# Reworked schedule at the start and end of the softmax tail: gather order, load pacing, last-chunk order and PSUM banks for the log-sum rows

A Trainium2 kernel in raw Bass, reviewed for correctness before it was run.

## The reference

~~~python
import numpy as np
import jax
import jax.numpy as jnp
def _softmax(x, axis=-1):
    return jax.nn.softmax(x, axis=axis)
def _gelu(x):
    return jax.nn.gelu(x, approximate=True)
def _silu(x):
    return jax.nn.silu(x)
def _sigmoid(x):
    return jax.nn.sigmoid(x)
def _layernorm(x, axis=-1, eps=1e-05):
    m = jnp.mean(x, axis=axis, keepdims=True)
    v = jnp.var(x, axis=axis, keepdims=True)
    return (x - m) / jnp.sqrt(v + eps)
def _scatter_add(tgt, idx, src, axis=0):
    return tgt.at[idx].add(src)
def _segment_sum(src, seg, n):
    return jax.ops.segment_sum(src, seg, n)
kernel_name = 'mk_gnn_resnorm_d1_gnn_r8_ec00a8'
def setup_inputs(seed: int=0):
    np.random.seed(seed)
    _w = jnp.asarray
    def _rec_inputs():
        import jax
        import jax.numpy as jnp
        _gk = jax.random.key(seed)
        x = -0.000202 + 1 * jax.random.normal(jax.random.fold_in(_gk, 1), (6250, 128), jnp.float32)
        src = jax.random.randint(jax.random.fold_in(_gk, 2), (200000,), 0, 6250, jnp.int32)
        dst = jnp.minimum((6250 * jax.random.uniform(jax.random.fold_in(_gk, 3), (200000,)) ** 2.0).astype(jnp.int32), 49999)
        _o = jnp.argsort(dst, stable=True)
        src = src[_o]
        dst = dst[_o]
        edge_attr_128 = -4.21973e-05 + 0.999841 * jax.random.normal(jax.random.fold_in(_gk, 12), (200000, 128), jnp.float32)
        return (x, src, dst, edge_attr_128)
    x, src, dst, edge_attr_128 = _rec_inputs()
    def _L0_gnn_setup():
        import jax, jax.numpy as jnp
        import numpy as np
        EPS = 1e-05
        def layer_norm(x, g, b):
            m = x.mean(-1, keepdims=True)
            v = ((x - m) ** 2).mean(-1, keepdims=True)
            return (x - m) * jax.lax.rsqrt(v + EPS) * g + b
        H, N, E, F = (8, 6250, 75000, 128)
        D = F // H
        key = jax.random.key(seed)
        ks = jax.random.split(key, 16)
        f32 = jnp.float32
        sF = 1.0 / np.sqrt(F)
        s2D = 1.0 / np.sqrt(2 * D)
        sD = 1.0 / np.sqrt(D)
        inp = {'x_node': jax.random.normal(ks[0], (N, F), f32), 'x_edge': jax.random.normal(ks[1], (E, F), f32), 'src': jax.random.randint(ks[2], (E,), 0, N, jnp.int32), 'dst': jax.random.randint(ks[3], (E,), 0, N, jnp.int32), 'Wq': jax.random.normal(ks[4], (H, F, D), f32) * sF, 'Wk': jax.random.normal(ks[5], (H, F, D), f32) * sF, 'Wv': jax.random.normal(ks[6], (H, F, D), f32) * sF, 'Wke': jax.random.normal(ks[7], (H, F, D), f32) * sF, 'Wve': jax.random.normal(ks[8], (H, F, D), f32) * sF, 'gq': jnp.ones((H, D), f32), 'bq': jnp.zeros((H, D), f32), 'gk': jnp.ones((H, D), f32), 'bk': jnp.zeros((H, D), f32), 'gv': jnp.ones((H, D), f32), 'bv': jnp.zeros((H, D), f32), 'gke': jnp.ones((H, D), f32), 'bke': jnp.zeros((H, D), f32), 'gve': jnp.ones((H, D), f32), 'bve': jnp.zeros((H, D), f32), 'relk_W': jax.random.normal(ks[9], (2 * D, D), f32) * s2D, 'relk_b': jnp.zeros((D,), f32), 'relk_g': jnp.ones((D,), f32), 'relk_beta': jnp.zeros((D,), f32), 'relv_W': jax.random.normal(ks[10], (2 * D, D), f32) * s2D, 'relv_b': jnp.zeros((D,), f32), 'relv_g': jnp.ones((D,), f32), 'relv_beta': jnp.zeros((D,), f32), 'z_W': jax.random.normal(ks[11], (D, D), f32) * sD, 'z_b': jnp.zeros((D,), f32), 'z_g': jnp.ones((D,), f32), 'z_beta': jnp.zeros((D,), f32)}
        return inp
    _L0_gnn_all = _L0_gnn_setup()
    _L0_gnn_in = {k: v for k, v in _L0_gnn_all.items() if k in ('Wq', 'Wk', 'Wv', 'Wke', 'Wve', 'gq', 'bq', 'gk', 'bk', 'gv', 'bv', 'gke', 'bke', 'gve', 'bve', 'relk_W', 'relk_b', 'relk_g', 'relk_beta', 'relv_W', 'relv_b', 'relv_g', 'relv_beta', 'z_W', 'z_b', 'z_g', 'z_beta')}
    del _L0_gnn_all
    return {'x': x, 'src': src, 'dst': dst, 'edge_attr_128': edge_attr_128, 'L0_gnn_Wq': _L0_gnn_in['Wq'], 'L0_gnn_Wk': _L0_gnn_in['Wk'], 'L0_gnn_Wv': _L0_gnn_in['Wv'], 'L0_gnn_Wke': _L0_gnn_in['Wke'], 'L0_gnn_Wve': _L0_gnn_in['Wve'], 'L0_gnn_gq': _L0_gnn_in['gq'], 'L0_gnn_bq': _L0_gnn_in['bq'], 'L0_gnn_gk': _L0_gnn_in['gk'], 'L0_gnn_bk': _L0_gnn_in['bk'], 'L0_gnn_gv': _L0_gnn_in['gv'], 'L0_gnn_bv': _L0_gnn_in['bv'], 'L0_gnn_gke': _L0_gnn_in['gke'], 'L0_gnn_bke': _L0_gnn_in['bke'], 'L0_gnn_gve': _L0_gnn_in['gve'], 'L0_gnn_bve': _L0_gnn_in['bve'], 'L0_gnn_relk_W': _L0_gnn_in['relk_W'], 'L0_gnn_relk_b': _L0_gnn_in['relk_b'], 'L0_gnn_relk_g': _L0_gnn_in['relk_g'], 'L0_gnn_relk_beta': _L0_gnn_in['relk_beta'], 'L0_gnn_relv_W': _L0_gnn_in['relv_W'], 'L0_gnn_relv_b': _L0_gnn_in['relv_b'], 'L0_gnn_relv_g': _L0_gnn_in['relv_g'], 'L0_gnn_relv_beta': _L0_gnn_in['relv_beta'], 'L0_gnn_z_W': _L0_gnn_in['z_W'], 'L0_gnn_z_b': _L0_gnn_in['z_b'], 'L0_gnn_z_g': _L0_gnn_in['z_g'], 'L0_gnn_z_beta': _L0_gnn_in['z_beta']}
def reference(x, src, dst, edge_attr_128, L0_gnn_Wq, L0_gnn_Wk, L0_gnn_Wv, L0_gnn_Wke, L0_gnn_Wve, L0_gnn_gq, L0_gnn_bq, L0_gnn_gk, L0_gnn_bk, L0_gnn_gv, L0_gnn_bv, L0_gnn_gke, L0_gnn_bke, L0_gnn_gve, L0_gnn_bve, L0_gnn_relk_W, L0_gnn_relk_b, L0_gnn_relk_g, L0_gnn_relk_beta, L0_gnn_relv_W, L0_gnn_relv_b, L0_gnn_relv_g, L0_gnn_relv_beta, L0_gnn_z_W, L0_gnn_z_b, L0_gnn_z_g, L0_gnn_z_beta):
    import jax
    import jax.numpy as jnp
    def _L0_gnn_ref(x_node, x_edge, Wq, Wk, Wv, Wke, Wve, gq, bq, gk, bk, gv, bv, gke, bke, gve, bve, relk_W, relk_b, relk_g, relk_beta, relv_W, relv_b, relv_g, relv_beta, z_W, z_b, z_g, z_beta, src, dst):
        import jax, jax.numpy as jnp
        import numpy as np
        EPS = 1e-05
        def layer_norm(x, g, b):
            m = x.mean(-1, keepdims=True)
            v = ((x - m) ** 2).mean(-1, keepdims=True)
            return (x - m) * jax.lax.rsqrt(v + EPS) * g + b
        N = x_node.shape[0]
        q = layer_norm(jnp.einsum('nf,hfd->hnd', x_node, Wq), gq[:, None, :], bq[:, None, :])
        k = layer_norm(jnp.einsum('nf,hfd->hnd', x_node, Wk), gk[:, None, :], bk[:, None, :])
        v = layer_norm(jnp.einsum('nf,hfd->hnd', x_node, Wv), gv[:, None, :], bv[:, None, :])
        ke = layer_norm(jnp.einsum('ef,hfd->hed', x_edge, Wke), gke[:, None, :], bke[:, None, :])
        ve = layer_norm(jnp.einsum('ef,hfd->hed', x_edge, Wve), gve[:, None, :], bve[:, None, :])
        rel_k = layer_norm(jnp.concatenate([ke, k[:, src]], -1) @ relk_W + relk_b, relk_g, relk_beta)
        qk = jnp.sum(q[:, dst] * rel_k, -1) / 4.0
        qkT = qk.T
        m = jax.ops.segment_max(qkT, dst, num_segments=N)
        se = jax.ops.segment_sum(jnp.exp(qkT - m[dst]), dst, num_segments=N)
        lse = jnp.log(se) + m
        rel_v = layer_norm(jnp.concatenate([ve, v[:, src]], -1) @ relv_W + relv_b, relv_g, relv_beta)
        logw = qk - lse.T[:, dst]
        h = jnp.transpose(logw[..., None] * rel_v, (1, 0, 2))
        agg = jax.ops.segment_sum(h, dst, num_segments=N)
        z = jax.nn.relu(agg @ z_W + z_b)
        z = layer_norm(z, z_g, z_beta)
        return z.reshape(N, -1)
    x = _layernorm(x + _L0_gnn_ref(x, edge_attr_128, L0_gnn_Wq, L0_gnn_Wk, L0_gnn_Wv, L0_gnn_Wke, L0_gnn_Wve, L0_gnn_gq, L0_gnn_bq, L0_gnn_gk, L0_gnn_bk, L0_gnn_gv, L0_gnn_bv, L0_gnn_gke, L0_gnn_bke, L0_gnn_gve, L0_gnn_bve, L0_gnn_relk_W, L0_gnn_relk_b, L0_gnn_relk_g, L0_gnn_relk_beta, L0_gnn_relv_W, L0_gnn_relv_b, L0_gnn_relv_g, L0_gnn_relv_beta, L0_gnn_z_W, L0_gnn_z_b, L0_gnn_z_g, L0_gnn_z_beta, src, dst), axis=-1)
    return x
_drawn_inputs = setup_inputs
def setup_inputs(seed=0):
    import zlib
    import numpy as np
    out = dict(_drawn_inputs(seed))
    spreads = {'L0_gnn_gq': (1.0, 0.569),
     'L0_gnn_bq': (0.0, 0.436),
     'L0_gnn_gk': (1.0, 0.6),
     'L0_gnn_bk': (0.0, 0.8),
     'L0_gnn_gv': (1.0, 0.2),
     'L0_gnn_bv': (0.0, 0.1),
     'L0_gnn_gke': (1.0, 0.6),
     'L0_gnn_bke': (0.0, 0.8),
     'L0_gnn_gve': (1.0, 0.2),
     'L0_gnn_bve': (0.0, 0.1),
     'L0_gnn_relk_b': (0.0, 0.8),
     'L0_gnn_relk_g': (1.0, 0.2),
     'L0_gnn_relk_beta': (0.0, 2.0),
     'L0_gnn_relv_b': (0.0, 0.1),
     'L0_gnn_relv_g': (1.0, 0.2),
     'L0_gnn_relv_beta': (0.0, 0.1),
     'L0_gnn_z_b': (0.0, 0.8),
     'L0_gnn_z_g': (1.0, 0.2),
     'L0_gnn_z_beta': (0.0, 0.1)}
    factors = {}
    for name, (base, spread) in spreads.items():
        noise = np.random.default_rng([zlib.crc32(name.encode()), seed]).standard_normal(out[name].shape)
        drawn = base * np.exp(spread * noise) if base else spread * noise
        out[name] = jnp.asarray(drawn.astype(out[name].dtype))
    for name, factor in factors.items():
        out[name] = (out[name] * factor).astype(out[name].dtype)
    return out
~~~

## The kernel before

This version passed the check below.

Parts that the change does not touch are left out, as marked.

~~~python
import numpy as np
import concourse.bass as bass
from concourse import mybir
from contextlib import ExitStack
P = 128
N, E, F, H, D = 6250, 200000, 128, 8, 16
C = D - 1
HC = H * C
TILES = 4
GE = TILES * P
GROUPS = -(-E // GE)
KT = -(-E // (P * P))
ROWS = KT * P
KF_P = E // ROWS
FULL_T = E // P
PART_E = E - FULL_T * P
BLOCKS = -(-N // P)
NODES = BLOCKS * P
LAST = N - (BLOCKS - 1) * P
EPS = 1e-5
AW = H * (2 * C + 1)
CHUNKS = P // H
CT = -(-(-(-E // P)) // CHUNKS)
CE = CT * P
PLACES = CHUNKS * CE
BIG = 1.0e30
FAR = 8000
OUT_RANK = 256.0
ZERO_ROW = GROUPS * GE
SUM_ROWS = ZERO_ROW + P + ROWS
QROWS = N + P
BATCH = 3
BE = BATCH * GE
BATCHES = -(-GROUPS // BATCH)
FEAT_PAD = BATCHES * BE - E
NW = 3 * HC + F + 2 * HC
FB = 4
ONES = 0x3F803F80
UNROLL = 12
PEEL = 25
STORE_LAG = 12
CB = P // CHUNKS
CODE_SETS = -(-BLOCKS // CB)
FIRSTS_AT = 385
NSUB = 14
SUB = CE // NSUB
PARTS = [(0, 1), (1, 2), (2, 4), (4, 8), (8, 11), (11, NSUB)]
HALF = KT * P
CHAIN_AT = GROUPS + 3
ROWS_AT = GROUPS + 7
CHAIN_SETS = [(0, 0), (0, 4), (HALF, 0), (HALF, 4), (0, 8), (HALF, 8)]
CHAIN_PARTS = [(0, 8), (8, 12), (12, KT)]
ZG = 1
ALU_MULT, ALU_ADD = mybir.AluOpType.mult, mybir.AluOpType.add
def edge_attention(nc, a, out):
    f32, bf16, i32, u32 = mybir.dt.float32, mybir.dt.bfloat16, mybir.dt.int32, mybir.dt.uint32
    ctx = ExitStack()
    with ctx:
        def sb(name, shape, dt=f32):
            return ctx.enter_context(nc.sbuf_tensor(name, shape, dt))
        def dram(name, shape, dt=f32):
            return nc.dram_tensor(name, shape, dt, kind="Internal").ap()
# ... lines 63 to 73 left out
        banks = ctx.enter_context(nc.psum_tensor("banks", [P, 8, 512], f32))
# ... lines 75 to 92 left out
        def sb_mid(name, shape, dt=f32):
            return mid.enter_context(nc.sbuf_tensor(name, shape, dt))
# ... lines 95 to 103 left out
        def sb_late(name, shape, dt=f32):
            return ctx.enter_context(nc.sbuf_tensor(name, shape, dt, side="right"))
# ... lines 106 to 144 left out
class Phase:
    def __init__(self, nc):
        self.nc, self.scope, self.sems = nc, ExitStack(), []
    def sb(self, name, shape, dt=mybir.dt.float32):
        return self.scope.enter_context(self.nc.sbuf_tensor(name, shape, dt))
    def sem(self, name):
        self.sems.append(self.nc.alloc_semaphore(name=name))
# ... lines 152 to 156 left out
def start(nc, a, t):
    f32, bf16, i32, u32 = mybir.dt.float32, mybir.dt.bfloat16, mybir.dt.int32, mybir.dt.uint32
    ALU, ACT, AX = mybir.AluOpType, mybir.ActivationFunctionType, mybir.AxisListType
# ... lines 160 to 162 left out
    PAIRS = BLOCKS // 2
    NP = PAIRS + 1
    assert BLOCKS % 2 == 1
    SLOTS = 4
    SETS = -(-BLOCKS // SLOTS)
    PICKS = [(0, 16), (16, 34), (34, BLOCKS)]
    XR = 4
    SETS_AT = 12
    SET_AT = {c: [k for k in range(SETS) if min(9 * k // 8, SETS_AT) == c] for c in range(SETS_AT + 1)}
    LB_AT = SETS_AT
    FEAT_AT, FRESH_AT, KEY_AT = 16, 18, 20
    RANK_AT = 1
    ZEROS_AT = 15
# ... lines 176 to 312 left out
    EDGES, CONSTS, MASKS = 13, 27 + C, 8
    SMALLS = 5 + 2 + 2 + 10 + 3
# ... lines 315 to 321 left out
    lbn_ps, pre_ps = bank[7][:, 0:BLOCKS], bank[7][:, P:P + 2 * BLOCKS]
    def picked(b0, b1):
        w = 2 * KT + 1
        return bank[3 + PICKS.index((b0, b1)) % 2][:, 0:(b1 - b0) * w].rearrange("p (b c) -> p b c", c=w)
# ... lines 326 to 329 left out
    with nc.allow_non_contiguous_dma(reason="small weight and index layouts"), nc.Block(no_gpsimd_drain=True) as block:
        @block.sync
        def _(sp):
# ... lines 333 to 336 left out
            LOW = 96
# ... lines 338 to 491 left out
        ALL_MASKS = MASKS + 4
        @block.vector
        def _(dve):
# ... lines 495 to 564 left out
            def tiles_of(i):
# ... lines 566 to 571 left out
                link(v.tensor_tensor(out=t_f[:, b0:b1], in0=t_f[:, b0:b1], in1=picked(b0, b1)[:, :, 2 * KT], op=ALU.add))
                v.tensor_copy(out=t_i[:, b0:b1], in_=t_f[:, b0:b1]).then_inc(s_t, 1)
            dve.wait_ge(s_car, 1)
            link(v.tensor_scalar(out=key_f[:, 0, :], in0=loc[:, 0, :], scalar1=car_ps[:, 0:1], scalar2=None, op0=ALU.add))
# ... lines 576 to 743 left out
        def _(act):
# ... lines 745 to 778 left out
            sc_.activation(t["w_node"][:, 0:HC], bank[5][:, 0:HC], ACT.Copy).then_inc(s_wev, 1)
            sc_.activation(by_head(t["w_node"][:, HC:3 * HC]), halves(bank[5][:, HC:3 * HC]), ACT.Copy).then_inc(s_wev, 1)
            sc_.activation(t["w_node"][:, 3 * HC:3 * HC + F], bank[5][:, 3 * HC:3 * HC + F], ACT.Copy).then_inc(s_wev, 1)
            sc_.activation(by_head(t["w_node"][:, 3 * HC + F:NW]), halves(bank[6][:, 0:2 * HC]), ACT.Copy).then_inc(s_wev, 1)
            sc_.activation(by_head(t["table_bias"][:]), halves(bank[6][:, 2 * HC:4 * HC]), ACT.Copy).then_inc(s_wev, 1)
            sc_.activation(t["q_bias"][:], bank[2][:, P:2 * P], ACT.Copy).then_inc(s_wev, 1)
            sc_.activation(t["zfold"][:], bank[2][:, 2 * P:3 * P], ACT.Copy).then_inc(s_wev, 1)
            sc_.activation(by_head(t["w_edge"][:, 0:2 * HC]), halves(bank[7][:, 0:2 * HC]), ACT.Copy).then_inc(s_wev, 1)
            sc_.activation(by_head(t["w_edge"][:, 2 * HC:4 * HC]), halves(bank[7][:, 2 * HC:4 * HC]), ACT.Copy).then_inc(s_wev, 1)
            for c in range(NP + 5):
                n = c - 2
# ... lines 790 to 930 left out
def edges(nc, a, t):
    f32, bf16, i32, u32 = mybir.dt.float32, mybir.dt.bfloat16, mybir.dt.int32, mybir.dt.uint32
    ALU, ACT, AX = mybir.AluOpType, mybir.ActivationFunctionType, mybir.AxisListType
# ... lines 934 to 936 left out
    EA, QR, RR, PR, HR, OR, AG, ZR, WR = 4, 6, 3, 6, 6, 6, 4, 3, 4
# ... lines 938 to 988 left out
    SET_G = P // TILES
# ... lines 990 to 1005 left out
    passed = {n: nc.alloc_semaphore(name=n) for n in ("firsts_low", "firsts_mid", "firsts_high", "chains_loaded", "chain_T", "chain_T_copied", "chain_summed",
                                                      "chain_back", "chain_back_copied")}
    passed.update({f"x_piece{i}": nc.alloc_semaphore(name=f"x_piece{i}") for i in range(len(PARTS))})
# ... lines 1009 to 1019 left out
    with nc.Block(no_gpsimd_drain=True) as block:
        @block.sync
        def _(sp):
            r_used = sp.alloc_register("sp_used")
            r_w = [sp.alloc_register(f"sp_first_rank{j}") for j in range(TILES)]
            def load_firsts(kk):
                g0, g1 = kk * SET_G, min((kk + 1) * SET_G, GROUPS)
                sp.dma_start(firsts[0:(g1 - g0) * TILES, kk, :], first_rows[g0:g1, 0, :, :]).then_inc(s_fl if kk < 8 else s_fm if kk < KT - 1 else s_fh, 16)
            qk_rows = t["qk_d"].rearrange("h (c e) -> (h c) e", e=CE)
            flags = t["fresh_d"].rearrange("(c e) -> c e", e=CE)
            fresh = t["fresh_room"][:].bitcast(bf16)
            def load_piece(k):
# ... lines 1032 to 1034 left out
                sp.wait_ge(s_qst[(b - 1) % 2], 16 * ((b - 1) // 2 + 1))
                sp.dma_start(t["x"][:, a0 * SUB:a1 * SUB], qk_rows[:, a0 * SUB:a1 * SUB]).then_inc(s_x[k], 16)
                sp.dma_start(fresh[:, a0 * SUB:a1 * SUB], flags[:, a0 * SUB:a1 * SUB].unsqueeze(0).to_broadcast([H, CHUNKS, (a1 - a0) * SUB])).then_inc(s_x[k], 16)
            def body(c, i, loop):
                if is_group(c, loop):
# ... lines 1040 to 1077 left out
                if not loop and (0 <= kk < KT - 2 or c == (KT - 1) * SET_G + STORE_LAG + 1):
                    kk = min(kk, KT - 2)
                    if kk in (0, KT - 2):
                        for k in range(AG):
                            sp.wait_ge(s_sst[k], 16 * len(range(k, (kk + 1 if kk else KT - 2) * SET_G, AG)))
                    load_firsts(kk)
                if not loop and c == ROWS_AT:
# ... lines 1085 to 1102 left out
        def _(pe):
# ... lines 1104 to 1136 left out
            def body(c, i, loop):
                if is_group(c, loop):
                    n, k = UNROLL * i + c, c % EA
                    pe.wait_ge(s_ea[k], 16 * use(c, i, EA) if loop or c < GROUPS - 1 else 16 * use(c, i, EA) + 16)
                    if loop or c >= 1:
                        pe.wait_ge(s_eat, n)
# ... lines 1143 to 1149 left out
                if is_batch_end(x, loop):
                    n, ng = UNROLL * i + x, groups_in(x, loop)
                    x0 = x - (ng - 1)
                    pe.wait_ge(s_qk, n + 1)
                    pe.wait_ge(s_eat, UNROLL * i + c + 1 if is_group(c, loop) else GROUPS)
                    if not is_group(c, loop):
                        pe.wait_ge(s_oht, min(c - 4, GROUPS))
# ... lines 1157 to 1187 left out
                if is_group(x, loop):
                    n, kb = UNROLL * i + x, (x // BATCH) % FB
                    pe.wait_ge(s_ft[kb], 32 * (i + (x // BATCH) // FB + 1))
                    pe.wait_ge(s_eat, UNROLL * i + c + 1 if is_group(c, loop) else GROUPS)
                    if not is_group(c, loop):
                        pe.wait_ge(s_oht, n)
# ... lines 1194 to 1311 left out
        def _(pool):
            g = nc.gpsimd
            g.iota(thr_i, pattern=[[CE, CHUNKS + 1]], base=0, channel_multiplier=0).then_inc(s_k, 1)
            g.iota(p_i[:, 0:1], pattern=[[0, 1]], base=0, channel_multiplier=1).then_inc(s_k, 1)
            g.iota(c_i, pattern=[[0, CB], [1, CHUNKS]], base=0, channel_multiplier=0).then_inc(s_k, 1)
# ... lines 1317 to 1445 left out
            for half in range(2):
                chain_scan(v, t, 0, half).then_inc(s_cs, 1)
            dve.wait_ge(s_cs, 2)
            dve.wait_ge(s_cc, len(CHAIN_SETS))
            for half in range(2):
                chain_scan(v, t, 1, half).then_inc(s_cs, 1)
    ph.close([])
    return ph.sems, passed
def tail(nc, a, t, out):
    f32, bf16, i32, u32 = mybir.dt.float32, mybir.dt.bfloat16, mybir.dt.int32, mybir.dt.uint32
    ALU, ACT, AX = mybir.AluOpType, mybir.ActivationFunctionType, mybir.AxisListType
    ident, rows16, banks, bank = t["ident"], t["rows16"], t["banks"], t["bank"]
    TIL = SUB // P
    HALF_E = SUB // 2
    RS, LR = 4, 2
    NBK, XBR, KEPT, UP, GR = 4, 9, 36, 36, 4
    TURNS = -(-BLOCKS // NBK)
    GROUPS_C = CODE_SETS
    assert HALF_E * 2 == SUB and TIL <= 8 and KEPT % NBK == 0 and UP % NBK == 0 and BLOCKS - KEPT <= KT
    ph = Phase(nc)
    sb, sem = ph.sb, ph.sem
    x, fresh_room = t["x"], t["fresh_room"]
    sb("t_rooms", [P, CE + CE // 2])
    m = sb("t_m", [P, CE + 1])
    fresh = fresh_room[:].bitcast(bf16)
    ratio = sb("t_ratio", [P, RS, SUB])
    lse_sb = sb("t_lse_sb", [P, LR, TIL, P])
    sums = sb("t_sums", [P, KEPT, AW])
    xt_t = chain_views(t)[0]
    firsts, ends, idx, nident, same_c, same_b, cen = (t[k] for k in ("firsts", "ends", "idx", "nident", "same_c", "same_b", "cen"))
    back = firsts
    low = lse_sb[0:H, 0, :, :].rearrange("p t c -> p (t c)")[:, 0:PLACES - E]
    ocx, ocxt = t["ocx"], t["ocx"][:].rearrange("p (g n) -> p g n", n=P)
    b_col = sb("t_b_col", [P, H])
# ... lines 1480 to 1482 left out
    def sums_of(n):
        b = NBK * n
        return sums[:, b:b + NBK, :] if b < KEPT else firsts[:, b - KEPT:min(b - KEPT + NBK, KT), :]
    late = lambda i, n: fresh_room[0:1, P * i:P * (i + n)]
    row, ab = late(0, 3).rearrange("o (r c) -> o r c", r=3), late(3, 2).rearrange("o (r c) -> o r c", r=2)
    mc, mp, sc, ln_s, lin = (late(i, 1) for i in range(5, 10))
    xb = [fresh_room[:, 10 * P + NBK * P * i:10 * P + NBK * P * (i + 1)].rearrange("p (b f) -> p b f", b=NBK) for i in range(XBR)]
    at = [0]
    def room(*shape):
# ... lines 1492 to 1507 left out
    r1 = [room(NBK) for _ in range(2)]
    assert at[0] <= CE
    passed = t["passed"]
    s_fh, s_ct, s_cc, s_cs, s_cb, s_cbc = (passed[n] for n in ("firsts_high", "chain_T", "chain_T_copied", "chain_summed", "chain_back", "chain_back_copied"))
    s_x = [passed[f"x_piece{i}"] for i in range(len(PARTS))]
    s_pre, s_ch, s_add = sem("tail_pads"), sem("tail_dve_chain"), sem("chain_added")
    s_low = sem("tail_pads_stored")
    s_oct, s_occ = sem("tail_nodes_chunks_T"), sem("tail_nodes_chunks_copied")
    s_m, s_e, s_d, s_xe, s_xd, s_s, s_ln, s_t, s_lc = (sem("run_max"), sem("minus_max"), sem("max_steps"), sem("exp_ready"),
                                                       sem("ratio_ready"), sem("run_sum"), sem("ln_ready"), sem("lse_T"), sem("lse_copied"))
    s_ls = [sem(f"lse_stored{i}") for i in range(LR)]
    s_end, s_tp, s_ab, s_abx, s_sc, s_lns, s_lin, s_lc1, s_bc, s_rep, s_bdl, s_car = (
        sem("ends_ready"), sem("ends_T"), sem("carry_steps"), sem("carry_exp"), sem("carry_sums"), sem("carry_ln"), sem("carry_rows"),
        sem("carry_col"), sem("carry_by_head"), sem("carry_spread"), sem("carry_blocks"), sem("carry_of_nodes"))
    s_sg = [sem(f"sums_gathered{i}") for i in range(GR)]
    s_lg = [sem(f"lse_gathered{i}") for i in range(GR)]
    s_xl = [sem(f"x_loaded{i}") for i in range(XBR)]
    s_bias, s_biasc = sem("biases_spread"), sem("biases_copied")
    s_o = [sem(f"out_stored{i}") for i in range(2)]
    names = ("ld lab lex lln l0 lsr lsf lse a1 a2 ag agt_ps agt z_ps relu zc_ps zq var lnv r zn xb y m1 yc yq v1 l1 r1 o").split()
    s = {n: sem("fin_" + n) for n in names}
    def turn(n):
        if not 0 <= n < TURNS:
            return None
        whole = n < TURNS - 1 or BLOCKS % NBK == 0 and LAST == P
        return (NBK, P) if whole else (BLOCKS - NBK * n, LAST)
    def landed(n):
        return 16 * (NBK * (n // GR) + turn(n)[0])
    def centred(n, rows, nb, part):
        pair = banks[rows, 3:5, :] if n % 2 == 0 else banks[rows, 5:7, :]
        both = pair.rearrange("p k (b s f) -> p k b s f", b=2, s=2)[:, :, :, part, :]
        return both if nb == NBK else both[:, 0, 0:nb, :]
    def centred_block(n, b):
        k = (3 + b // 2) if n % 2 == 0 else (5 + b // 2)
        return bank[k][:, (b % 2) * 2 * F:(b % 2 + 1) * 2 * F]
    assert TURNS * NBK - BLOCKS == 3
    with nc.allow_non_contiguous_dma(reason="rows of 512 bytes"), nc.Block(no_gpsimd_drain=True) as block:
        @block.gpsimd
        def _(pool):
            g = nc.gpsimd
            g.memset(low, -BIG).then_inc(s_pre, 1)
            last_sum = pool.alloc_register("last_sum_row")
            sums_less_2 = pool.to_reg(SUM_ROWS - 2)
            pool.reg_add(last_sum, sums_less_2, 1)
            for k in range(KT):
                pool.wait_ge(s_cbc, k // 2 + 1)
                g.indirect_dma_start(out=t["sums_d"], out_offset=bass.IndirectOffsetOnAxis(ap=t["carry_idx"][:, k:k + 1].bitcast(u32), axis=0),
                                     in_=back[:, k, :], in_offset=None,
                                     bounds_check=last_sum, oob_is_err=True, compute_op=ALU.add).then_inc(s_add, 16)
            pool.wait_ge(s_add, 16 * KT)
            def gather_sums(n):
                if n >= GR:
                    pool.wait_ge(s_sg[n % GR], landed(n - GR))
                for b in range(turn(n)[0]):
                    g.indirect_dma_start(out=sums_of(n)[:, b, :], out_offset=None, in_=t["sums_d"],
                                         in_offset=bass.IndirectOffsetOnAxis(ap=t["sum_idx"][:, NBK * n + b:NBK * n + b + 1].bitcast(u32), axis=0),
                                         bounds_check=last_sum, oob_is_err=True).then_inc(s_sg[n % GR], 16)
            def gather_lse(n):
                if n >= GR:
                    pool.wait_ge(s_lg[n % GR], landed(n - GR))
                for b in range(turn(n)[0]):
                    g.indirect_dma_start(out=la[:, n, b, :], out_offset=None, in_=t["lse_d"],
                                         in_offset=bass.IndirectOffsetOnAxis(ap=idx[:, NBK * n + b:NBK * n + b + 1].bitcast(u32), axis=0),
                                         bounds_check=last_row, oob_is_err=True).then_inc(s_lg[n % GR], 16)
            last_row = pool.alloc_register("last_lse_row")
            rows_less_2 = pool.to_reg(CE * CHUNKS - 2)
            pool.reg_add(last_row, rows_less_2, 1)
            for n in range(UP // NBK):
                gather_sums(n)
            for q in range(LR):
                pool.wait_ge(s_ls[q], 16 * len(range(q, NSUB, LR)))
            for n in range(TURNS):
                gather_lse(n)
                if 3 <= n < 3 + TURNS - UP // NBK:
                    gather_sums(UP // NBK + n - 3)
        @block.sync
        def _(sp):
            rows = t["qk_d"].rearrange("h (c e) -> (h c) e", e=CE)
            sp.wait_ge(s_pre, 1)
            sp.dma_start(t["qk_d"][:, E:PLACES], low).then_inc(s_low, 16)
            for k in (3, 4, 5):
                a0, a1_ = PARTS[k]
                if k == 3:
                    sp.wait_ge(s_cb, 7)
                if k == 4:
                    sp.wait_ge(s_add, 16 * KT)
                if k == 5:
                    sp.wait_ge(s_low, 16)
                sp.dma_start(x[:, a0 * SUB:a1_ * SUB], rows[:, a0 * SUB:a1_ * SUB]).then_inc(s_x[k], 16)
            def load(n):
                if turn(n):
                    nb, rows = turn(n)
                    sp.dma_start(xb[n % XBR][0:rows, 0:nb, :],
                                 a["x"][P * NBK * n:P * NBK * n + nb * rows, :].rearrange("(b p) f -> p b f", p=rows)).then_inc(s_xl[n % XBR], 16)
            for k in range(NSUB):
                sp.wait_ge(s_lc, 2 * (k + 1))
                sp.dma_start(t["lse_d"].rearrange("(e c) h -> e (c h)", c=CHUNKS)[k * SUB:(k + 1) * SUB, :].rearrange("(t p) c -> p t c", p=P), lse_sb[:, k % LR, :, :]).then_inc(s_ls[k % LR], 16)
            sp.wait_ge(s_d, NSUB)
            for n in range(XBR):
                load(n)
            for q in range(LR):
                sp.wait_ge(s_ls[q], 16 * len(range(q, NSUB, LR)))
            for n in range(TURNS):
                nb, rows = turn(n)
                sp.wait_ge(s["o"], n + 1)
                sp.dma_start(out[P * NBK * n:P * NBK * n + nb * rows, :].rearrange("(b p) f -> p b f", p=rows), o[n % 2][0:rows, 0:nb, :]).then_inc(s_o[n % 2], 16)
                load(n + XBR)
            for q in range(2):
                sp.wait_ge(s_o[q], 16 * len(range(q, TURNS, 2)))
        @block.vector
        def _(dve):
# ... lines 1619 to 1626 left out
            link(v.memset(m[:, 0:1], -BIG))
            def run_sum(k):
                lo, hi = k * SUB, (k + 1) * SUB
                dve.wait_ge(s_xe, k + 1)
                dve.wait_ge(s_xd, k + 1)
                if k >= 1:
                    dve.wait_ge(s_s, k)
                v.tensor_tensor_scan(out=x[:, lo:hi], data0=ratio[:, k % RS, :], data1=x[:, lo:hi],
                                     initial=x[:, lo - 1:lo] if k else 0.0, op0=ALU.mult, op1=ALU.add).then_inc(s_s, 1)
            for k in range(NSUB):
                lo, hi = k * SUB, (k + 1) * SUB
                for part, (a0, _) in enumerate(PARTS):
                    if k == a0:
# ... lines 1640 to 1642 left out
                v.tensor_tensor_scan(out=m[:, lo + 1:hi + 1], data0=fresh[:, lo:hi], data1=x[:, lo:hi],
                                     initial=m[:, lo:lo + 1] if k else -BIG, op0=ALU.add, op1=ALU.max).then_inc(s_m, 1)
                dve.wait_ge(s_m, k + 1)
                if k >= RS:
                    dve.wait_ge(s_t, k - RS + 1)
                link(v.tensor_tensor(out=ratio[:, k % RS, :], in0=m[:, lo:hi], in1=m[:, lo + 1:hi + 1], op=ALU.subtract))
                v.tensor_tensor(out=ratio[:, k % RS, :], in0=ratio[:, k % RS, :], in1=fresh[:, lo:hi], op=ALU.add).then_inc(s_d, 1)
                if k == 0:
                    dve.wait_ge(s_cc, 7)
                    dve.wait_ge(s_cs, 4)
                    for half in range(2):
                        chain_scan(v, t, 2, half).then_inc(s_cs, 1)
                if k >= 1:
                    run_sum(k - 1)
            v.tensor_copy(out=ends[:, 0:1], in_=m[:, CE:CE + 1]).then_inc(s_end, 1)
            dve.wait_ge(s_tp, 1)
            link(v.tensor_copy(out=row[:, 0:2, :], in_=bank[7][0:1, 0:2 * P].rearrange("o (r c) -> o r c", r=2)))
            for h in range(H):
                v.tensor_tensor_scan(out=by_c(mc, h), data0=by_c(row[0:1, 1, :], h), data1=by_c(row[0:1, 0, :], h),
                                     initial=-BIG, op0=ALU.add, op1=ALU.max).then_inc(s_ch, 1)
                done[0] += 1
            dve.wait_ge(s_ch, done[0])
            link(v.memset(mp, -BIG))
            link(v.memset(lin, -BIG))
            link(v.tensor_copy(out=of(mp)[:, :, 1:CHUNKS], in_=of(mc)[:, :, 0:CHUNKS - 1]))
            link(v.tensor_tensor(out=ab[:, 0, :], in0=mp, in1=mc, op=ALU.subtract))
            v.tensor_tensor(out=ab[:, 0, :], in0=ab[:, 0, :], in1=row[:, 1, :], op=ALU.add).then_inc(s_ab, 1)
            v.tensor_tensor(out=ab[:, 1, :], in0=row[:, 0, :], in1=mc, op=ALU.subtract).then_inc(s_ab, 1)
            run_sum(NSUB - 1)
            dve.wait_ge(s_s, NSUB)
            v.tensor_copy(out=ends[:, 2:3], in_=x[:, CE - 1:CE]).then_inc(s_end, 1)
            dve.wait_ge(s_tp, 2)
            dve.wait_ge(s_abx, 1)
            link(v.tensor_tensor(out=row[:, 2, :], in0=ab[:, 1, :], in1=bank[7][0:1, 2 * P:3 * P], op=ALU.mult))
            for h in range(H):
                v.tensor_tensor_scan(out=by_c(sc, h), data0=by_c(ab[0:1, 0, :], h), data1=by_c(row[0:1, 2, :], h),
                                     initial=0.0, op0=ALU.mult, op1=ALU.add).then_inc(s_ch, 1)
                done[0] += 1
            dve.wait_ge(s_ch, done[0])
            v.tensor_copy(out=row[:, 0, :], in_=sc).then_inc(s_sc, 1)
            dve.wait_ge(s_lns, 1)
            v.tensor_tensor(out=of(lin)[:, :, 1:CHUNKS], in0=of(ln_s)[:, :, 0:CHUNKS - 1], in1=of(mc)[:, :, 0:CHUNKS - 1], op=ALU.add).then_inc(s_lin, 1)
            dve.wait_ge(s_lc1, 1)
            v.tensor_tensor(out=b_col[:], in0=same_b[:, :, 0], in1=bank[7][:, 3 * P:3 * P + 1].to_broadcast([P, H]), op=ALU.mult).then_inc(s_bc, 1)
            dve.wait_ge(s_rep, 1)
            v.tensor_tensor(out=bdl[:], in0=same_b[:], in1=bank[7][:, 3 * P + H:3 * P + 2 * H].unsqueeze(1).to_broadcast([P, CB, H]), op=ALU.mult).then_inc(s_bdl, 1)
# ... lines 1689 to 1693 left out
            def add_beta(n):
                nb, rows = turn(n)
                dve.wait_ge(s_xl[n % XBR], 16 * (n // XBR + 1))
                v.tensor_tensor(out=xb[n % XBR][0:rows, 0:nb, :], in0=xb[n % XBR][0:rows, 0:nb, :],
                                in1=beta_b[0:rows, :].unsqueeze(1).to_broadcast([rows, nb, F]), op=ALU.add).then_inc(s["xb"], 1)
            for n in range(XBR):
                add_beta(n)
            for c in range(TURNS + 6):
                n = c
                if turn(n):
                    nb, rows = turn(n)
                    rr, bs = slice(0, rows), slice(NBK * n, NBK * n + nb)
                    if n >= XBR:
                        add_beta(n)
                n = c - 1
# ... lines 1709 to 1734 left out
                if turn(n):
                    nb, rows = turn(n)
                    rr, bs = slice(0, rows), slice(NBK * n, NBK * n + nb)
                    dve.wait_ge(s_lg[n % GR], landed(n))
                    if n >= 2:
                        dve.wait_ge(s["l0"], n - 1)
# ... lines 1741 to 1752 left out
                if turn(n):
                    nb, rows = turn(n)
                    rr, bs = slice(0, rows), slice(NBK * n, NBK * n + nb)
                    dve.wait_ge(s["lse"], n + 1)
                    dve.wait_ge(s_sg[n % GR], landed(n))
                    if n >= 1:
                        dve.wait_ge(s["ag"], n)
# ... lines 1760 to 1764 left out
                if turn(n):
# ... lines 1766 to 1772 left out
                    v.tensor_tensor(out=out_.rearrange("p (k b) (h d) -> p k (b h) d", k=2, d=D) if whole else hd(out_)[:, 0, :, :],
                                    in0=centred(n, rr, nb, 1).rearrange("p k b (h d) -> p k b h d", d=D) if whole else centred(n, rr, nb, 1).rearrange("p b (h d) -> p (b h) d", d=D),
                                    in1=(r_.rearrange("p (k b) h -> p k (b h)", k=2).unsqueeze(3).to_broadcast([rows, 2, 2 * H, D]) if whole
                                         else r_[:, 0, :].unsqueeze(2).to_broadcast([rows, H, D])), op=ALU.mult).then_inc(s["zn"], 1)
                n = c - 1
                if turn(n):
# ... lines 1779 to 1786 left out
                if turn(n):
# ... lines 1788 to 1791 left out
                    if n >= 1:
                        dve.wait_ge(s["yc"], n)
                    v.tensor_tensor(out=y[rr, 0:nb, :], in0=zn[n % 2][rr, 0:nb, :], in1=xb[n % XBR][rr, 0:nb, :], op=ALU.add).then_inc(s["y"], 1)
                n = c - 5
                if turn(n):
# ... lines 1797 to 1819 left out
        def _(act):
            flags = t["fresh_d"].rearrange("(c e) -> c e", e=CE)
            def load_fresh(k):
                a0, a1_ = PARTS[k]
                act.dma_start(fresh[:, a0 * SUB:a1_ * SUB], flags[:, a0 * SUB:a1_ * SUB].unsqueeze(0).to_broadcast([H, CHUNKS, (a1_ - a0) * SUB])).then_inc(s_x[k], 16)
            sc_ = nc.scalar
            for kk in (4, 5):
                act.wait_ge(s_cb, kk + 1)
                chain_copy(sc_, t, (2 * kk, 2 * kk + 1), bank[6 + kk % 2]).then_inc(s_cbc, 1)
            load_fresh(3)
            act.wait_ge(s_bias, 1)
            sc_.activation(zb_col[:], bank[7][:, 0:1], ACT.Copy).then_inc(s_biasc, 1)
            sc_.activation(beta_b[:], bank[7][:, P:2 * P], ACT.Copy).then_inc(s_biasc, 1)
            act.wait_ge(s_oct, 1)
            sc_.activation(ocxt[:, 0:4, :].rearrange("p g n -> p (g n)"), bank[4][:, 0:4 * P], ACT.Copy).then_inc(s_occ, 1)
            sc_.activation(ocxt[:, 4:GROUPS_C, :].rearrange("p g n -> p (g n)"), bank[5][:, 0:(GROUPS_C - 4) * P], ACT.Copy).then_inc(s_occ, 1)
            act.wait_ge(s_ct, 7)
            sc_.activation(xt_t.rearrange("p (i n) -> p i n", i=2)[:, :, HALF - P:HALF], bank[6][:, 0:2 * P].rearrange("p (i n) -> p i n", i=2), ACT.Copy).then_inc(s_cc, 1)
            act.wait_ge(s_cb, 7)
            chain_copy(sc_, t, (KT - 1,), bank[7]).then_inc(s_cbc, 1)
            def ln_of(k):
                act.wait_ge(s_s, k + 1)
                sc_.activation(ratio[:, k % RS, :], x[:, k * SUB:(k + 1) * SUB], ACT.Ln).then_inc(s_ln, 1)
            def copy_lse(k):
                act.wait_ge(s_t, k + 1)
                if k == 0:
                    act.wait_ge(s_low, 16)
                if k >= LR:
                    act.wait_ge(s_ls[k % LR], 16 * (k // LR))
                by_place = lambda ap: ap.rearrange("p t (c h) -> p t c h", h=H)
                by_head = lambda ap: ap.rearrange("p (t h c) -> p t c h", h=H, c=CHUNKS)
                sc_.activation(by_place(lse_sb[:, k % LR, 0:4, :]), by_head(bank[4][:, 0:4 * P]), ACT.Copy).then_inc(s_lc, 1)
                sc_.activation(by_place(lse_sb[:, k % LR, 4:TIL, :]), by_head(bank[5][:, 0:(TIL - 4) * P]), ACT.Copy).then_inc(s_lc, 1)
            for k in range(NSUB):
                lo, hi = k * SUB, (k + 1) * SUB
                if k in (4, 6):
                    load_fresh(4 if k == 4 else 5)
                act.wait_ge(s_e, k + 1)
                sc_.activation(x[:, lo:hi].rearrange("p (b e) -> p b e", b=2), banks[:, 2 * (k % 2):2 * (k % 2) + 2, 0:HALF_E], ACT.Exp).then_inc(s_xe, 1)
                act.wait_ge(s_d, k + 1)
                sc_.activation(ratio[:, k % RS, :], ratio[:, k % RS, :], ACT.Exp).then_inc(s_xd, 1)
                if k >= 2:
                    ln_of(k - 2)
                if k >= 3:
                    copy_lse(k - 3)
            act.wait_ge(s_ab, 2)
            sc_.activation(ab, ab, ACT.Exp).then_inc(s_abx, 1)
            ln_of(NSUB - 2)
            copy_lse(NSUB - 3)
            ln_of(NSUB - 1)
            copy_lse(NSUB - 2)
            act.wait_ge(s_sc, 1)
            sc_.activation(ln_s, sc, ACT.Ln).then_inc(s_lns, 1)
            copy_lse(NSUB - 1)
            for c in range(TURNS + 6):
                n = c - 4
                if turn(n):
                    nb, rows = turn(n)
                    rr = slice(0, rows)
                    act.wait_ge(s["var"], n + 1)
                    if n >= 1:
                        act.wait_ge(s["r"], n)
                    sc_.activation(lnv[rr, 0:nb, :], var[n % 2][rr, 0:nb, :], ACT.Ln, bias=t["eps_c"][rr, 0:1], scale=1.0 / D).then_inc(s["lnv"], 1)
                n = c - 4
                if turn(n):
# ... lines 1885 to 1946 left out
                if turn(n):
# ... lines 1948 to 1950 left out
                    if n >= 1:
                        act.wait_ge(s["var"], n)
                    sc_.activation(zq[rr, 0:nb, :].rearrange("p (k b) f -> p k b f", k=2) if nb == NBK else zq[rr, 0:nb, :],
                                   centred(n, rr, nb, 0), ACT.Square).then_inc(s["zq"], 1)
                n = c - 1
# ... lines 1956 to 1970 left out
        @block.tensor
        def _(pe):
            for kk in (4, 5):
                pe.wait_ge(s_cs, 4)
                pe.wait_ge(s_cbc, kk - 1)
                chain_back(nc, t, (2 * kk, 2 * kk + 1), bank[6 + kk % 2]).then_inc(s_cb, 1)
            pe.wait_ge(s_cbc, 6)
            nc.tensor.matmul(bank[7][:, 0:1], t["zb_row"][:], t["one_c"][0:1, 0:1], start=True, stop=True)
            nc.tensor.matmul(bank[7][:, P:2 * P], t["ones_row"][:], t["beta_row"][:], start=True, stop=True).then_inc(s_bias, 1)
            for gq in range(GROUPS_C):
                at_ = bank[4][:, gq * P:(gq + 1) * P] if gq < 4 else bank[5][:, (gq - 4) * P:(gq - 3) * P]
                last = nc.tensor.transpose(at_, ocx[:, gq * P:(gq + 1) * P], ident[:])
            last.then_inc(s_oct, 1)
            def lse_rows(k):
                pe.wait_ge(s_ln, k + 1)
                if k >= 1:
                    pe.wait_ge(s_lc, 2 * k)
                else:
                    pe.wait_ge(s_occ, 2)
                for j in range(TIL):
                    at_ = bank[4][:, j * P:(j + 1) * P] if j < 4 else bank[5][:, (j - 4) * P:(j - 3) * P]
                    nc.tensor.matmul(at_, ratio[:, k % RS, j * P:(j + 1) * P], ident[:], start=True, stop=False)
                    last = nc.tensor.matmul(at_, m[:, 1 + k * SUB + j * P:1 + k * SUB + (j + 1) * P], ident[:], start=False, stop=True)
                last.then_inc(s_t, 1)
            pe.wait_ge(s_fh, 16)
            chain_in(nc, t, [(0, KT - 1), (HALF, KT - 1)], bank[6]).then_inc(s_ct, 1)
            for k in range(NSUB):
                lo, hi = k * SUB, (k + 1) * SUB
                pe.wait_ge(s_m, k + 1)
                if k >= 2:
                    pe.wait_ge(s_xe, k - 1)
                for half in range(2):
                    e0 = lo + half * HALF_E
                    at_ = bank[2 * (k % 2) + half][:, 0:HALF_E]
                    nc.tensor.matmul(at_, ident[:], x[:, e0:e0 + HALF_E], start=True, stop=False)
                    last = nc.tensor.matmul(at_, nident[:], m[:, e0 + 1:e0 + 1 + HALF_E], start=False, stop=True)
                last.then_inc(s_e, 1)
                if k >= 3:
                    lse_rows(k - 3)
                if k == 0:
                    pe.wait_ge(s_cs, 6)
                    pe.wait_ge(s_biasc, 2)
                    chain_back(nc, t, (KT - 1,), bank[7]).then_inc(s_cb, 1)
            pe.wait_ge(s_end, 1)
            pe.wait_ge(s_cbc, 7)
            nc.tensor.transpose(bank[7][0:1, 0:P], ends[:, 0:1], ident[:])
            nc.tensor.transpose(bank[7][0:1, P:2 * P], ends[:, 1:2], ident[:]).then_inc(s_tp, 1)
            lse_rows(NSUB - 3)
            lse_rows(NSUB - 2)
            pe.wait_ge(s_end, 2)
            pe.wait_ge(s_ab, 2)
            nc.tensor.transpose(bank[7][0:1, 2 * P:3 * P], ends[:, 2:3], ident[:]).then_inc(s_tp, 1)
            lse_rows(NSUB - 1)
            pe.wait_ge(s_lin, 1)
            nc.tensor.matmul(bank[7][:, 3 * P:3 * P + 1], lin[0:1, :], t["one_c"][0:1, 0:1], start=True, stop=True).then_inc(s_lc1, 1)
# ... lines 2026 to 2030 left out
            last.then_inc(s_car, 1)
            pe.wait_ge(s_xe, NSUB)
            pe.wait_ge(s_lc, 2 * NSUB)
            for c in range(TURNS + 2):
                n = c - 2
# ... lines 2036 to 2063 left out
_WEIGHTS = ["Wq", "Wk", "Wv", "Wke", "Wve", "gq", "bq", "gk", "bk", "gv", "bv", "gke", "bke", "gve", "bve",
            "relk_W", "relk_b", "relk_g", "relk_beta", "relv_W", "relv_b", "relv_g", "relv_beta", "z_W", "z_b", "z_g", "z_beta"]
def kernel(**inputs):
# ... lines 2067 to 2072 left out
    for short, name in names.items():
        arr = np.ascontiguousarray(inputs[name])
        arrays["in_" + short] = arr
        aps[short] = nc.dram_tensor("in_" + short, arr.shape, mybir.dt.from_np(arr.dtype), kind="ExternalInput").ap()
    out = nc.dram_tensor("out_0", (N, F), mybir.dt.float32, kind="ExternalOutput").ap()
# ... lines 2078 to 2081 left out
~~~

## The change

The change shortens the tail phase. All gathers of per-node sums are issued ahead of the log-sum gathers, and pieces 4 of `x` and `fresh` start loading earlier. The final running sum and the last logarithms move ahead of the carry computation. The log-sum rows of the two chunks before the last go to the PSUM banks that the exponent step has just finished with, so the tensor engine no longer waits for the scalar engine's copies.

~~~diff
--- before.py
+++ after.py
@@ -1457,12 +1457,12 @@
     ident, rows16, banks, bank = t["ident"], t["rows16"], t["banks"], t["bank"]
     TIL = SUB // P
     HALF_E = SUB // 2
     RS, LR = 4, 2
-    NBK, XBR, KEPT, UP, GR = 4, 9, 36, 36, 4
+    NBK, XBR, KEPT, GR = 4, 9, 36, 4
     TURNS = -(-BLOCKS // NBK)
     GROUPS_C = CODE_SETS
-    assert HALF_E * 2 == SUB and TIL <= 8 and KEPT % NBK == 0 and UP % NBK == 0 and BLOCKS - KEPT <= KT
+    assert HALF_E * 2 == SUB and TIL <= 8 and KEPT % NBK == 0 and BLOCKS - KEPT <= KT
     ph = Phase(nc)
     sb, sem = ph.sb, ph.sem
     x, fresh_room = t["x"], t["fresh_room"]
     sb("t_rooms", [P, CE + CE // 2])
@@ -1530,8 +1530,10 @@
         if not 0 <= n < TURNS:
             return None
         whole = n < TURNS - 1 or BLOCKS % NBK == 0 and LAST == P
         return (NBK, P) if whole else (BLOCKS - NBK * n, LAST)
+    def rows_bank(k):
+        return {NSUB - 3: 2 * ((NSUB - 2) % 2), NSUB - 2: 2 * ((NSUB - 1) % 2)}.get(k, 4)
     def landed(n):
         return 16 * (NBK * (n // GR) + turn(n)[0])
     def centred(n, rows, nb, part):
         pair = banks[rows, 3:5, :] if n % 2 == 0 else banks[rows, 5:7, :]
@@ -1571,16 +1573,14 @@
                                          bounds_check=last_row, oob_is_err=True).then_inc(s_lg[n % GR], 16)
             last_row = pool.alloc_register("last_lse_row")
             rows_less_2 = pool.to_reg(CE * CHUNKS - 2)
             pool.reg_add(last_row, rows_less_2, 1)
-            for n in range(UP // NBK):
+            for n in range(TURNS):
                 gather_sums(n)
             for q in range(LR):
                 pool.wait_ge(s_ls[q], 16 * len(range(q, NSUB, LR)))
             for n in range(TURNS):
                 gather_lse(n)
-                if 3 <= n < 3 + TURNS - UP // NBK:
-                    gather_sums(UP // NBK + n - 3)
         @block.sync
         def _(sp):
             rows = t["qk_d"].rearrange("h (c e) -> (h c) e", e=CE)
             sp.wait_ge(s_pre, 1)
@@ -1589,10 +1589,11 @@
                 a0, a1_ = PARTS[k]
                 if k == 3:
                     sp.wait_ge(s_cb, 7)
                 if k == 4:
+                    sp.wait_ge(s_add, 16 * 6)
+                if k == 5:
                     sp.wait_ge(s_add, 16 * KT)
-                if k == 5:
                     sp.wait_ge(s_low, 16)
                 sp.dma_start(x[:, a0 * SUB:a1_ * SUB], rows[:, a0 * SUB:a1_ * SUB]).then_inc(s_x[k], 16)
             def load(n):
                 if turn(n):
@@ -1654,8 +1655,11 @@
                         chain_scan(v, t, 2, half).then_inc(s_cs, 1)
                 if k >= 1:
                     run_sum(k - 1)
             v.tensor_copy(out=ends[:, 0:1], in_=m[:, CE:CE + 1]).then_inc(s_end, 1)
+            run_sum(NSUB - 1)
+            dve.wait_ge(s_s, NSUB)
+            v.tensor_copy(out=ends[:, 2:3], in_=x[:, CE - 1:CE]).then_inc(s_end, 1)
             dve.wait_ge(s_tp, 1)
             link(v.tensor_copy(out=row[:, 0:2, :], in_=bank[7][0:1, 0:2 * P].rearrange("o (r c) -> o r c", r=2)))
             for h in range(H):
                 v.tensor_tensor_scan(out=by_c(mc, h), data0=by_c(row[0:1, 1, :], h), data1=by_c(row[0:1, 0, :], h),
@@ -1667,11 +1671,8 @@
             link(v.tensor_copy(out=of(mp)[:, :, 1:CHUNKS], in_=of(mc)[:, :, 0:CHUNKS - 1]))
             link(v.tensor_tensor(out=ab[:, 0, :], in0=mp, in1=mc, op=ALU.subtract))
             v.tensor_tensor(out=ab[:, 0, :], in0=ab[:, 0, :], in1=row[:, 1, :], op=ALU.add).then_inc(s_ab, 1)
             v.tensor_tensor(out=ab[:, 1, :], in0=row[:, 0, :], in1=mc, op=ALU.subtract).then_inc(s_ab, 1)
-            run_sum(NSUB - 1)
-            dve.wait_ge(s_s, NSUB)
-            v.tensor_copy(out=ends[:, 2:3], in_=x[:, CE - 1:CE]).then_inc(s_end, 1)
             dve.wait_ge(s_tp, 2)
             dve.wait_ge(s_abx, 1)
             link(v.tensor_tensor(out=row[:, 2, :], in0=ab[:, 1, :], in1=bank[7][0:1, 2 * P:3 * P], op=ALU.mult))
             for h in range(H):
@@ -1840,34 +1841,35 @@
             def ln_of(k):
                 act.wait_ge(s_s, k + 1)
                 sc_.activation(ratio[:, k % RS, :], x[:, k * SUB:(k + 1) * SUB], ACT.Ln).then_inc(s_ln, 1)
             def copy_lse(k):
+                b0 = rows_bank(k)
                 act.wait_ge(s_t, k + 1)
                 if k == 0:
                     act.wait_ge(s_low, 16)
                 if k >= LR:
                     act.wait_ge(s_ls[k % LR], 16 * (k // LR))
                 by_place = lambda ap: ap.rearrange("p t (c h) -> p t c h", h=H)
                 by_head = lambda ap: ap.rearrange("p (t h c) -> p t c h", h=H, c=CHUNKS)
-                sc_.activation(by_place(lse_sb[:, k % LR, 0:4, :]), by_head(bank[4][:, 0:4 * P]), ACT.Copy).then_inc(s_lc, 1)
-                sc_.activation(by_place(lse_sb[:, k % LR, 4:TIL, :]), by_head(bank[5][:, 0:(TIL - 4) * P]), ACT.Copy).then_inc(s_lc, 1)
+                sc_.activation(by_place(lse_sb[:, k % LR, 0:4, :]), by_head(bank[b0][:, 0:4 * P]), ACT.Copy).then_inc(s_lc, 1)
+                sc_.activation(by_place(lse_sb[:, k % LR, 4:TIL, :]), by_head(bank[b0 + 1][:, 0:(TIL - 4) * P]), ACT.Copy).then_inc(s_lc, 1)
             for k in range(NSUB):
                 lo, hi = k * SUB, (k + 1) * SUB
-                if k in (4, 6):
-                    load_fresh(4 if k == 4 else 5)
+                if k in (3, 6):
+                    load_fresh(4 if k == 3 else 5)
                 act.wait_ge(s_e, k + 1)
                 sc_.activation(x[:, lo:hi].rearrange("p (b e) -> p b e", b=2), banks[:, 2 * (k % 2):2 * (k % 2) + 2, 0:HALF_E], ACT.Exp).then_inc(s_xe, 1)
                 act.wait_ge(s_d, k + 1)
                 sc_.activation(ratio[:, k % RS, :], ratio[:, k % RS, :], ACT.Exp).then_inc(s_xd, 1)
                 if k >= 2:
                     ln_of(k - 2)
                 if k >= 3:
                     copy_lse(k - 3)
+            ln_of(NSUB - 2)
+            ln_of(NSUB - 1)
+            copy_lse(NSUB - 3)
             act.wait_ge(s_ab, 2)
             sc_.activation(ab, ab, ACT.Exp).then_inc(s_abx, 1)
-            ln_of(NSUB - 2)
-            copy_lse(NSUB - 3)
-            ln_of(NSUB - 1)
             copy_lse(NSUB - 2)
             act.wait_ge(s_sc, 1)
             sc_.activation(ln_s, sc, ACT.Ln).then_inc(s_lns, 1)
             copy_lse(NSUB - 1)
@@ -1982,14 +1984,19 @@
                 last = nc.tensor.transpose(at_, ocx[:, gq * P:(gq + 1) * P], ident[:])
             last.then_inc(s_oct, 1)
             def lse_rows(k):
                 pe.wait_ge(s_ln, k + 1)
-                if k >= 1:
+                b0 = rows_bank(k)
+                if b0 < 4:
+                    pe.wait_ge(s_xe, k + 2)
+                elif k == NSUB - 1:
+                    pe.wait_ge(s_lc, 2 * (NSUB - 3))
+                elif k >= 1:
                     pe.wait_ge(s_lc, 2 * k)
                 else:
                     pe.wait_ge(s_occ, 2)
                 for j in range(TIL):
-                    at_ = bank[4][:, j * P:(j + 1) * P] if j < 4 else bank[5][:, (j - 4) * P:(j - 3) * P]
+                    at_ = bank[b0][:, j * P:(j + 1) * P] if j < 4 else bank[b0 + 1][:, (j - 4) * P:(j - 3) * P]
                     nc.tensor.matmul(at_, ratio[:, k % RS, j * P:(j + 1) * P], ident[:], start=True, stop=False)
                     last = nc.tensor.matmul(at_, m[:, 1 + k * SUB + j * P:1 + k * SUB + (j + 1) * P], ident[:], start=False, stop=True)
                 last.then_inc(s_t, 1)
             pe.wait_ge(s_fh, 16)
~~~

## The check

The check is the build for the chip, then a run in the instruction-level simulator with its race detector on. The run must end, and the outputs must be finite and agree with the reference within bounds. The ways it can end:

A. it passes
B. a data race: two accesses to the same memory (SBUF, PSUM or DRAM) that nothing orders, a PSUM bank conflict among them
C. a semaphore race: a wait that different increments can meet, or an increment or clear that is not ordered with a wait and can change what the wait sees
D. deadlock or hang: instructions wait on each other for ever, whether the build finds the cycle, the simulator stops, or the run times out
E. NaN or inf turns up in an output or on the way
F. wrong values: finite, but they differ from the reference by more than the check allows
G. a read of memory that was never written or still holds another tile's data, or an access out of bounds
H. the build refuses the kernel: no space, an operand or instruction that the hardware rules do not allow, or a check of the builder such as low-precision accumulation
I. the chip stops the program with an error

## The review, before the run

Constants: E=200000, KT=13, BLOCKS=49, TURNS=13, NSUB=14, SUB=896, TIL=7.

**PSUM banks of `lse_rows`.** `rows_bank(11)`=0, `rows_bank(12)`=2, and all other chunks use 4.
- Exp of chunk 12 reads banks 0–1, and `wait_ge(s_xe, 13)` covers it before `lse_rows(11)` writes.
- Exp of chunk 13 reads banks 2–3, and `wait_ge(s_xe, 14)` covers it before `lse_rows(12)`.
- `lse_rows(13)` returns to banks 4–5. Their last user is chunk 10, and `s_lc >= 22` means copies 0..10 are done.
- The carry matmuls come after `s_lin`. That follows `s_lns`, which ScalarE issues after `copy_lse(11)` and `copy_lse(12)`, so banks 0–3 are drained even if the carries use them.
- The turn loop still waits for `s_lc >= 28`.
- Each start/stop pair finishes before the next pair opens in its bank, as before.

**Order at the end.** `run_sum(13)` needs `s_xe` and `s_xd` at 14, both given in ScalarE's loop. `ln_of(13)` needs `s_s` at 14, which now comes before any DVE wait on `s_tp`. PE rewrites bank 7 only after `s_end >= 2` and `s_ab >= 2`, so DVE has finished reading it. `copy_lse(11)` needs only `lse_rows(11)` and five earlier stores on slot 1. No cycle was found. The `s_end` increments are both DVE's, in order.

**Ratio slots.** Chunks 11, 12 and 13 use slots 3, 0 and 1. `ln_of(13)` overwrites slot 1 only after `run_sum(13)` has read it.

**Gathers.** `gather_sums(9..12)` writes `firsts`, which is `back`, the source of the accumulate DMAs. Pool has already passed `wait_ge(s_add, 16 * KT)`, and PE's reads of `firsts` precede that through the chain semaphores. Counts: `s_sg[0]` gets 4+4+4+1 = 13 DMAs, and `landed(12)` = 16*13. Each ring semaphore has one turn outstanding, because `gather_sums` waits for `landed(n - GR)`.

**Loads.** Fresh piece 4 moves from k=3's successor to k=3. ScalarE has passed `s_cb >= 7` by then, so the chain scratch is finished. Piece 5 still waits for `s_low`. The padding starts at column 11840 of the last chunk, inside piece 5 (9856..12544), so piece 4 may go without that wait.

**The doubtful place: `sp.wait_ge(s_add, 16 * 6)`.** Pool issues 13 accumulate DMAs, each `.then_inc(s_add, 16)`, with no wait on `s_add` between them. Only `s_cbc` paces them.
- SP reaches this wait after `s_cb >= 7`. PE had waited for `s_cbc >= 6` before that, so adds 0..11 may all have been issued, and the thirteenth can follow.
- A count of 96 can therefore be made from any six completions, or from partial increments of more than six.
- The Trainium skill's DMA page says that DMAs in flight on one semaphore do not complete in a fixed order, and that an intermediate count does not tell which have landed.
- The old code waited only for the full 208 here, which is unambiguous.

Elsewhere the kernel avoids such counts. `firsts_low`, `firsts_mid` and `firsts_high` are separate, each piece of `x` has its own semaphore, and `gather_sums` waits for `landed(n - GR)` although its destinations are distinct buffers.

No visible buffer depends on this wait. Piece 4 of `x` appears to be free after `s_cb >= 7`, so the values should be right, and the wait looks like pacing. A detector that checks the wait itself would still reject it. One that only follows memory accesses would let it through.

**Numerics.** The same operations run on the same data in another order between engines. The shapes of the bank copies are unchanged.

Least trusted: the partial count on `s_add`.

Chances: A 0.27, B 0.06, C 0.59, D 0.03, E 0.01, F 0.02, G 0.01, H 0.005, I 0.005.

Forecast: C.

## The result

The version failed with a semaphore race.

~~~text
SemaphoreRace: SP (I-10412) waits for semaphore $117 chain_added >= 96, which can be met by Pool (I-10258) (incremented it to 16), Pool (I-10260) (incremented it to 32), Pool (I-10262) (incremented it to 48), Pool (I-10264) (incremented it to 64), Pool (I-10266) (incremented it to 80), Pool (I-10268) (incremented it to 96) and also by Pool (I-10272) (incremented it to 128), Pool (I-10274) (incremented it to 144), Pool (I-10276) (incremented it to 160), Pool (I-10278) (incremented it to 176), Pool (I-10280) (incremented it to 192), Pool (I-10282) (incremented it to 208): on hardware the wait may pass after either.
~~~

## The repair

A later version passed the same check. Against the failing version:

~~~diff
--- before.py
+++ after.py
@@ -1584,19 +1584,19 @@
         def _(sp):
             rows = t["qk_d"].rearrange("h (c e) -> (h c) e", e=CE)
             sp.wait_ge(s_pre, 1)
             sp.dma_start(t["qk_d"][:, E:PLACES], low).then_inc(s_low, 16)
             for k in (3, 4, 5):
                 a0, a1_ = PARTS[k]
                 if k == 3:
                     sp.wait_ge(s_cb, 7)
                 if k == 4:
-                    sp.wait_ge(s_add, 16 * 6)
+                    sp.wait_ge(s_m, 4)
                 if k == 5:
                     sp.wait_ge(s_add, 16 * KT)
                     sp.wait_ge(s_low, 16)
                 sp.dma_start(x[:, a0 * SUB:a1_ * SUB], rows[:, a0 * SUB:a1_ * SUB]).then_inc(s_x[k], 16)
             def load(n):
                 if turn(n):
                     nb, rows = turn(n)
                     sp.dma_start(xb[n % XBR][0:rows, 0:nb, :],
                                  a["x"][P * NBK * n:P * NBK * n + nb * rows, :].rearrange("(b p) f -> p b f", p=rows)).then_inc(s_xl[n % XBR], 16)
~~~

## Why

**The fault.** The change gives SP a new wait before piece 4 of `x`: `sp.wait_ge(s_add, 16 * 6)`, which is 96. Pool makes the increments in `for k in range(KT)`. With KT = 13 it issues thirteen accumulate DMAs, each ending in `compute_op=ALU.add).then_inc(s_add, 16)`. The full count is 13 * 16 = 208.

Inside that loop Pool waits only with `pool.wait_ge(s_cbc, k // 2 + 1)`. That wait shows the source rows are ready and says nothing about whether earlier adds have finished. The first wait on `s_add` in Pool is `pool.wait_ge(s_add, 16 * KT)`, after the loop.

**Order of events.** SP reaches the new wait after `sp.wait_ge(s_cb, 7)`. PE gives the seventh `s_cb` after `pe.wait_ge(s_cbc, 6)`. The adds k = 0 to 11 need at most `s_cbc` of 6, so twelve may already be in flight. The thirteenth needs 7.

Nothing orders the completions. The count 96 can come from the first six adds, or from increments of later ones that land sooner. The tool says this: the wait "can be met by" six increments that take the count to 96, "and also by" six whose counts run from 128 to 208. It ends "on hardware the wait may pass after either".

The earlier version waited for `16 * KT` before piece 4. Only all thirteen completions can reach 208, so that wait had one meaning.

**The repair.** It replaces the one line with `sp.wait_ge(s_m, 4)`. `s_m` is raised by 1 by each running-max scan. Those scans all run on VectorE, and `dve.wait_ge(s_m, k + 1)` follows each before the next. The count 4 therefore means that the scans of chunks 0 to 3 are done, and no other increment of `s_m` is shown.

No cycle follows. Chunks 0 to 3 lie in `PARTS` (0,1), (1,2) and (2,4), so the fourth scan needs neither piece 3 nor piece 4. The slot wait `if k >= RS` does not apply to them.

This is a cure of the reported wait, because no partial count of `s_add` remains. SP keeps `sp.wait_ge(s_add, 16 * KT)` for piece 5, and that is the full count. The repair does not order any six adds before piece 4, and the passing run shows that the check does not need that order for piece 4. Going back to `16 * KT` for piece 4 should also remove the race, at the price of the earlier load. That is not run on the changed version.

The rest of the change was not touched by the repair and passed with it: `rows_bank`, the new waits in `lse_rows`, the earlier `run_sum(NSUB - 1)`, the gather order and `load_fresh(4)` at `k == 3`. None of it has a part in this failure.

**Not settled.** The instruction numbers step by two, and I-10270, which by that spacing would be the seventh add (count 112), is in neither list. The message does not say why. The body of `chain_views` is left out, so the absence of a data dependency between piece 4 and the adds rests on the passing run.

## On a chip

The wait could pass on a chip after a mix of completions, since the Trainium skill's DMA page says that a DMA's engines finish independently and that an intermediate count does not tell which bytes have landed. No harm to values is shown: the repaired version loads piece 4 with no wait on the adds and passes, so the loose wait would probably alter only the moment at which that load starts. That rests on the skill page and the repair's simulator run, with no run on a chip.

## The review in hindsight

The review named the line, the semaphore and the mechanism, and forecast C. The deciding step was comparing the wait with the whole issue loop: thirteen DMAs of 16 each, "with no wait on `s_add` between them", against a threshold of 96. It then worked out that up to twelve adds could be in flight when SP arrives, so "A count of 96 can therefore be made from any six completions". The tool's message likewise lists, with instruction numbers, two sets of increments that can meet the wait.

It also separated the ambiguous wait from data damage: "No visible buffer depends on this wait." The repair bears this out, because it drops the dependence on the adds and passes. The other closed suspicions, among them the bank moves and the end ordering, were left unchanged by the repair and passed.

The 0.27 left on passing came from doubt whether the detector judges a wait apart from memory accesses. The result settles that it does.

## What to carry to other kernels

When a wait's threshold is lowered to start work earlier, count every increment of that semaphore that can be in flight at that moment, including those beyond the threshold. Where several DMAs in flight share one semaphore, a partial count names no particular DMA; wait for the full count, give the DMAs separate semaphores, or make the issuer wait before it sends more. If a check of every buffer the load touches shows that the wait only paces it, one choice is a semaphore whose increments come from one engine in a forced order, as in the repair. Here the race detector rejected an ambiguous wait although no buffer was shown to depend on it.
